# A change to a kernel

A Trainium2 kernel in raw Bass. Each change is traced through the code before it is run; then its result is given, and at the end why.

## The inputs

From the reference program:

~~~python
kernel_name = 'mk_decoder_postln_d1_seqx_r8_ff77a2'
~~~

The reference program's inputs, by name, type and shape:

~~~text
x: float32 [128, 64, 128]
ctx_1024: float32 [128, 64, 128]
L0_attn_W_in: float32 [384, 128]
L0_attn_W_out: float32 [128, 128]
L0_attn_ln_g: float32 [128]
L0_attn_ln_b: float32 [128]
L0_xattn_ln1_g: float32 [128]
L0_xattn_ln1_b: float32 [128]
L0_xattn_ln2_g: float32 [128]
L0_xattn_ln2_b: float32 [128]
L0_xattn_Wq: float32 [128, 1024]
L0_xattn_Wkv: float32 [128, 2048]
L0_xattn_Wo: float32 [1024, 128]
L0_ffn_W1: float32 [8, 128, 512]
L0_ffn_b1: float32 [8, 512]
L0_ffn_W2: float32 [8, 512, 128]
L0_ffn_b2: float32 [8, 128]
L0_ffn_Wg: float32 [128, 8]
L0_ffn_bg: float32 [8]
~~~

## The kernel

This version passes the check below. Parts that the changes do not touch are left out, as marked.

~~~python
import concourse.bass as bass
from concourse import mybir
from contextlib import ExitStack
FFN_ROWS = 256
def ffn_tiles(tokens, experts):
    most = (2 * tokens + experts * (FFN_ROWS - 1)) // FFN_ROWS
    return -(-most // 8) * 8
def decoder_layer(nc, x, ctx_in, w_in, w_out, ln_g, ln_b, ln1_g, ln1_b, ln2_g, ln2_b,
                  w_q, w_kv, w_o, expert_w, w_g, b_g, rot_cos, rot_sin, batch_of, eye,
                  before, expert_ids, region_base, row_ids, tile_ids, x_rows, y_rows, out):
    F32 = mybir.dt.float32
    BF16 = mybir.dt.bfloat16
# ... lines 13 to 17 left out
    B, S, D = x.shape
    P = 128
# ... lines 20 to 22 left out
    HD = 64
    H = w_q.shape[1] // HD
    HH = H // 2
# ... lines 26 to 32 left out
    E = w_g.shape[1]
# ... lines 34 to 36 left out
    T = FFN_ROWS
    TB = T // P
    CAP = N + T
# ... lines 40 to 44 left out
    QS_SCALE = 1.0 / HD ** 0.5
# ... lines 46 to 49 left out
    with ctx:
# ... lines 51 to 54 left out
        def sem(name):
            return ctx.enter_context(nc.semaphore(name))
# ... lines 57 to 69 left out
        score_hi = sb("score_hi", [P, H, D], F32R)
        score_lo = sb("score_lo", [P, H, D], F32R)
        value_w = sb("value_w", [P, H, D])
        win_raw = sb("win_raw", [P, 3, D])
        wout_raw = sb("wout_raw", [P, D])
        wq_raw = sb("wq_raw", [P, H * HD])
        wkv_raw = sb("wkv_raw", [P, 2 * H * HD])
        wo_raw = sb("wo_raw", [P, H // 2, D])
        wqT = sb("wqT", [P, H // 2, D])
        wkT = sb("wkT", [P, H // 2, D])
        wvT = sb("wvT", [P, H // 2, D])
# ... lines 81 to 84 left out
        mv_in = sb("mv_in", [P, 2, 2, 2])
# ... lines 86 to 110 left out
        u_sb = sb("u_sb", [P, 2, 2 * BT, H, S])
        tT = sb("tT", [P, 2, H, P])
# ... lines 113 to 177 left out
        f_x_upper = wq_raw[:].rearrange("p (n t) -> p n t", t=T)[:, 0:2]
        f_w_upper = wkT[:].rearrange("p (q c) d -> p q (c d)", q=2)
        f_xT_hi, f_xT_lo = (w[:].rearrange("p q l s -> p q (l s)") for w in (lT_hi, lT_lo))
        f_w1_hi, f_w1_lo = (w[:].rearrange("p (q h) d -> p q (h d)", q=H // FC)[:, 0:2] for w in (score_hi, score_lo))
        f_h = wkv_raw[:].rearrange("p (q c t) -> p q c t", q=2, t=T)
        f_yb = wqT[:, 0:2 * TB].rearrange("p (q b) d -> p q b d", q=2)
        f_y = wvT[:].rearrange("p (q b) d -> p q b d", q=RING)
# ... lines 185 to 198 left out
        ps_t = pb("ps_t")
        ps_u = pb("ps_u")
        ps_o = pb("ps_o")
# ... lines 202 to 204 left out
        def chain_bank(j):
            return ps_o if j < FILL and j % 2 else ps_a
# ... lines 207 to 220 left out
        F_XT = [ps_o[:, 0:T], ps_a[:, 0:T]]
        F_H = [ps_s, [ps_pT, ps_b]]
        F_Y = [ps_t[:, 0:TB * D], ps_u[:, 0:TB * D]]
        def KVT(j):
            return (ps_pT if 2 <= j < 4 else ps_u)[:, 0:BT * P]
        def U_BANK(n):
            return ps_t if n < 8 and n % 2 else ps_u
        s_norm = sem("s_norm")
        s_rot = sem("s_rot")
        s_lat = sem("s_lat")
        s_gate = sem("s_gate")
        s_place = sem("s_place")
# ... lines 233 to 239 stand in the diff
        prep_ps = sem("prep_ps")
        prep_act = sem("prep_act")
        prep_dve = sem("prep_dve")
        x_in = [sem(f"x_in{q}") for q in range(X_RING)]
        c_in = [sem(f"c_in{q}") for q in range(X_RING)]
        names = """in_stats in_moments in_eps in_rstd x_hat_done c_hat_done xT_ps xnT_done qkv_ps qkv_done sq_done
        qk_eps qk_rstd rot_turned rot_cosed rot_done kvp_done pick_done at_ps yT_done wo_ps
        neg_top_done g_lat_set kv_ps z1_done z1_stats z1_moments z1_eps z1_rstd x1_done l_hat_done
        kv_done kvT_ps kvT_done lT_done u_ps u_done s_ps max_done exp_done inv_done p_done pT_ps pT_done
        t_ps t_done o_ps z2_done z2_stats z2_moments z2_eps z2_rstd x2_done
        x2T_ps x2T_done gate_ps logits_done gexp_done top_done top_at_done den_i_done
        weight_done atf_done picked_done mask_done seen_done rows_kept rids_kept rank_ps pos_all_done pos_sel_done pos_f_done
        pos_done pad_ready cnt_ps tab tab_base tab_ready f_xT_ps f_x_upper_done f_xT_done f_w_upper_done f_w1_hi_done f_w1_lo_done f_h_ps f_h_done f_y_ps f_yb_done f_id_done f_y_done
        e_sum_done e_z_done e_stats e_moments e_eps e_rstd e_nm_done e_out_done""".split()
        (in_stats, in_moments, in_eps, in_rstd, x_hat_done, c_hat_done, xT_ps, xnT_done, qkv_ps, qkv_done, sq_done,
         qk_eps, qk_rstd, rot_turned, rot_cosed, rot_done, kvp_done, pick_done, at_ps, yT_done, wo_ps,
         neg_top_done, g_lat_set, kv_ps, z1_done, z1_stats, z1_moments, z1_eps, z1_rstd, x1_done, l_hat_done,
         kv_done, kvT_ps, kvT_done, lT_done, u_ps, u_done, s_ps, max_done, exp_done, inv_done,
# ... lines 258 to 262 left out
         e_moments, e_eps, e_rstd, e_nm_done, e_out_done) = [sem(n) for n in names]
        s_out = [sem("s_out0"), sem("s_out1")]
        x_routed = [sem("x_routed0"), sem("x_routed1")]
        pad_filled = sem("pad_filled")
        f_in = [sem(f"f_in{q}") for q in range(RING)]
        fw_in = [sem(f"fw_in{q}") for q in range(W_RING)]
        y_routed = [sem(f"y_routed{q}") for q in range(RING)]
        e_in = [sem(f"e_in{q}") for q in range(RING)]
        def count(n):
            return max(n, 0) if isinstance(n, int) else n
# ... lines 273 to 291 left out
            return not isinstance(t, int) or 0 <= t + lag < NT
        def unit_on(t, k):
            return not isinstance(t, int) or 0 <= 4 * t + k < UNITS * NT
        def pair_on(t, p):
            return on(t, 2 - p)
        def one(t):
            return bass.ds(t, 1)
        banks = [ps_s[0], ps_s[1], ps_pT, ps_b, ps_t]
        BANKS = len(banks)
        def turned_jobs(raw, lo, dst):
            return [("t", [raw[:, lo + (4 * g + c) * P:lo + (4 * g + c + 1) * P] for c in range(4)],
                     dst[:, 4 * g:4 * g + 4].rearrange("p c d -> p (c d)")) for g in range(2)]
# ... lines 304 to 314 stand in the diff
            return prep_act, ACT_JOBS.index(at) + 1
        block = ctx.enter_context(nc.Block())
        @block.sync
        def _(sp):
            def load(j):
                q = j % X_RING
                sp.wait_ge(z1_done, count(j - (X_RING - 1)))
                sp.wait_ge(c_hat_done, count(j - (X_RING - 1)))
                sp.dma_start(x_raw[:, q:q + 1, :], x_t[one(j), :, :].rearrange("t p d -> p t d")).then_inc(x_in[q], 16)
# ... lines 324 to 335 stand in the diff
            sp.dma_start(tids[:], tile_ids).then_inc(s_place, 16)
            sp.wait_ge(pad_ready, 2)
            pad_rows = pad_row[:].rearrange("p (o d) -> p o d", o=1).to_broadcast([P, TB, ROW])
            sp.dma_start(x_rows[E * CAP:E * CAP + T, :].rearrange("(b p) d -> p b d", p=P), pad_rows).then_inc(pad_filled, 16)
            load(4)
            load(5)
            def period(t, c):
                if on(t, 6):
                    load(t + 6)
            periods(sp, period)
            sp.wait_ge(tab_ready, 1)
            for e in range(E // 2):
                at = sp.value_load(pad_i[0:1, e:e + 1], min_val=0, max_val=E * CAP - T)
                sp.dma_start(x_rows[bass.ds(at, T), :].rearrange("(b p) d -> p b d", p=P), pad_rows).then_inc(pad_filled, 16)
            AHEAD = 3
            def weights(i, q):
                e = sp.value_load(exw_i[0:1, bass.ds(i, 1)], min_val=0, max_val=E - 1)
                sp.wait_ge(f_y_ps, count(i - (W_RING - 1)))
                settle(sp)
                sp.wait_ge(f_yb_done, count(i - (W_RING - 1)))
                settle(sp)
                sp.dma_start(f_w[q].rearrange("p (o f) -> p o f", o=1),
                             expert_w[bass.ds(e, 1), :, :].rearrange("e p f -> p e f")).then_inc(fw_in[q], 16)
            def ffn(i, q):
                base = sp.value_load(base_i[0:1, bass.ds(i, 1)], min_val=0, max_val=E * CAP)
                sp.wait_ge(f_y_done, count(TB * i - TB * (RING - 1)))
                settle(sp)
                sp.wait_ge(f_id_done, count(i - (RING - 1)))
                settle(sp)
                sp.dma_start(f_x[:, q % RING], x_rows[bass.ds(base, T), :].rearrange("(p b) d -> p b d", p=P)).then_inc(f_in[q % RING], 16)
                if not isinstance(i, int) or i + AHEAD < NF:
                    weights(i + AHEAD, (q + AHEAD) % W_RING)
            sp.wait_ge(tab_ready, 2)
            for i in range(AHEAD):
                weights(i, i)
            for s in x_routed:
                sp.wait_ge(s, 16 * NT)
            sp.wait_ge(pad_filled, 16 * (E + 1))
            rolled_turns(sp, NF, ffn, W_RING, W_RING)
            for s in y_routed:
                sp.wait_ge(s, 16 * TB * (NF // RING))
            def last_in(g, q):
                sp.wait_ge(e_sum_done, count(g - (RING - 1)))
                sp.wait_ge(e_z_done, count(g - (RING - 1)))
                sp.dma_start(e_y[:, q].rearrange("p s c d -> p (s c) d"),
# ... lines 381 to 383 left out
            for q in range(2):
                sp.wait_ge(s_out[q], 16 * (NZ // 2))
        @block.gpsimd
        def _(pool):
# ... lines 388 to 395 left out
            for dst, src in ((g_ctx, ln1_g), (b_ctx, ln1_b), (g_lat, ln2_g), (b_lat, ln2_b)):
                pool.dma_start(dst[:], src.rearrange("(p o) -> p o", o=1)).then_inc(s_lat, 16)
# ... lines 398 to 404 left out
            def scale(t, k):
                n, sl = t * 4 + k, k % 2
                pool.wait_ge(inv_done, n + 1)
                pool.wait_ge(pT_ps, count(n - 1))
# ... lines 409 to 422 left out
            def in_rstds(j):
                q = j % 2
                rstd(mv_in[:, q, :, 1], ve_in[:, q], rs_in[:, q], eps_ln, in_moments, 2 * j + 2, in_eps, in_rstd, j)
# ... lines 426 to 428 left out
            def qk_rstds(j):
                q = j % 2
                rstd(ss_qk[:, q], se_qk[:, q], rs_qk[:, q], eps_l2, sq_done, 2 * j + 2, qk_eps, qk_rstd, j)
            def ctx_hat(j):
                q = j % 2
                pool.wait_ge(in_rstd, j + 1)
                pool.wait_ge(kvT_ps, count(j - 1))
                nc.gpsimd.tensor_scalar(c_hat[:, q], c_raw[:, j % X_RING], mv_in[:, q, 1, 0:1], rs_in[:, q, 1:2],
                                        ALU.subtract, ALU.mult).then_inc(c_hat_done, 1)
# ... lines 438 to 442 left out
            def period(t, c):
                p = c % 2
                for k in range(UNITS):
# ... lines 446 to 449 left out
                    if k == 0 and on(t, 5):
                        in_rstds(t + 5)
                    if k == 0 and on(t, 4):
                        z1_rstds(t + 4)
                    if k == 1 and on(t, 5):
                        ctx_hat(t + 5)
                    if k == 1 and on(t, 4):
                        latent_hat(t + 4)
                    if k == 2 and on(t, 5):
                        qk_rstds(t + 5)
                    if k == 3 and on(t, -4):
                        route(t - 4, p, 0)
                    if k == 1 and on(t, -5):
                        route(t - 5, 1 - p, 1)
            pool.wait_ge(half_set, 7)
            in_rstds(0)
            in_rstds(1)
# ... lines 467 to 484 stand in the diff
            latent_hat(3)
            ctx_hat(4)
            qk_rstds(4)
            periods(pool, period)
            def ffn(i, q):
                pool.wait_ge(f_y_done, TB * (i + 1))
                settle(pool)
                pool.wait_ge(f_id_done, i + 1)
                for b in range(TB):
                    settle(pool)
                    pool.indirect_dma_start(
# ... lines 496 to 498 left out
            def last(g, q):
                if not isinstance(g, int) or g < NZ:
                    pool.wait_ge(e_in[q], (g + (RING - q)) * (16 // RING))
                    pool.wait_ge(e_out_done, count(ZT * g - ZT * (RING - 1)))
# ... lines 503 to 505 left out
                    o = (q - 1) % RING
                    rstd(e_mv[:, o, :, 1], e_ve[:, o], e_rs[:, o], eps_out, e_moments, ZT * g, e_eps, e_rstd, g - 1)
            turns(NZ, last, RING)
            last(NZ, 0)
        @block.scalar
        def _(act):
            act.dma_start(win_raw[:], w_in.rearrange("(c p) d -> p c d", p=P)).then_inc(s_win, 16)
            act.dma_start(wout_raw[:], w_out).then_inc(s_win, 16)
            act.dma_start(gcol[:], ln_g.rearrange("(p o) -> p o", o=1)).then_inc(s_norm, 16)
            act.dma_start(bcol[:], ln_b.rearrange("(p o) -> p o", o=1)).then_inc(s_norm, 16)
            act.dma_start(cosb[:], rot_cos).then_inc(s_rot, 16)
            act.dma_start(sinb[:], rot_sin).then_inc(s_rot, 16)
# ... lines 518 to 524 stand in the diff
                    nc.scalar.activation(woutT[:], bank[:, 3 * D:4 * D], ACT.Copy, scale=0.5).then_inc(prep_act, 1)
                elif kind == "t":
                    nc.scalar.activation(dst, bank[:], ACT.Copy).then_inc(prep_act, 1)
                elif kind == "m":
                    nc.scalar.activation(heads_of(g, score_hi[:]), bank[:].rearrange("p (c d) -> p c d", c=4), ACT.Copy,
                                         scale=QS_SCALE).then_inc(prep_act, 1)
                else:
                    nc.scalar.activation(dst, bank[:].rearrange("p (c d) -> p c d", c=4), ACT.Copy).then_inc(prep_act, 1)
            def x_turned(j):
                act.wait_ge(xT_ps, j + 1)
                nc.scalar.activation(xnT[:, j % 2], A_XT(j), ACT.Identity, scale=gcol[:, 0:1],
                                     bias=bcol[:, 0:1]).then_inc(xnT_done, 1)
            def keep_qkv(j):
                q = j % 2
                act.wait_ge(qkv_ps, j + 1)
                act.wait_ge(sq_done, 2 * j)
                nc.scalar.activation(qkv[:, q], A_QKV(j), ACT.Copy).then_inc(qkv_done, 1)
                for i in range(2):
                    nc.scalar.activation(sq_junk[:, i], A_QKV(j)[:, i * D:(i + 1) * D], ACT.Square,
                                         accum_out=ss_qk[:, q, i:i + 1]).then_inc(sq_done, 1)
            def keep_kvT(j):
                own = j % 4
                act.wait_ge(kvT_ps, j + 1)
                l_part, c_part = (KVT(j)[:, i * P:(i + 1) * P].rearrange("p (b s) -> p b s", b=BT) for i in range(2))
                nc.scalar.activation(kvT[:, own, 0:4:2], l_part, ACT.Identity, scale=g_lat[:, 0:1],
                                     bias=b_lat[:, 0:1]).then_inc(kvT_done, 1)
                nc.scalar.activation(lT_hi[:, own // 2, own % 2], KVT(j)[:, 0:P], ACT.Identity, scale=g_lat[:, 0:1],
                                     bias=b_lat[:, 0:1]).then_inc(kvT_done, 1)
                nc.scalar.activation(kvT[:, own, 1:4:2], c_part, ACT.Identity, scale=g_ctx[:, 0:1],
                                     bias=b_ctx[:, 0:1]).then_inc(kvT_done, 1)
            def keep_rows(j):
                act.wait_ge(kv_ps, j + 1)
                act.wait_ge(t_ps, count(4 * (j - 3)))
                nc.scalar.activation(kv_rows[:, j % KV_RING], KV_BACK.rearrange("p (b d) -> p b d", b=BT),
                                     ACT.Copy).then_inc(kv_done, 1)
            def keep_u(n):
                h, pair = 2 * (n % 8), n // 8 % 2
                act.wait_ge(u_ps, n + 1)
                nc.scalar.activation(u_sb[:, pair, :, h:h + 2, :].rearrange("p n h s -> p h n s"),
                                     U_BANK(n)[:].rearrange("p (h n s) -> p h n s", h=2, s=S), ACT.Copy).then_inc(u_done, 1)
            def exps(t, k):
                n, sl = t * 4 + k, k % 2
                act.wait_ge(max_done, n + 1)
                act.wait_ge(p_done, count(n - 1))
# ... lines 569 to 572 left out
            def keep_t(t, k, p):
# ... lines 574 to 578 left out
                nc.scalar.activation(tT[:, pp, hf * HH:(hf + 1) * HH, b * S:(b + 1) * S],
                                     ps_t[:].rearrange("p (h q) -> p h q", q=S), ACT.Copy).then_inc(t_done, 1)
            def period(t, c):
                p = c % 2
                p3, p2, p1 = (p + 3) % 2, p, (p + 1) % 2
                for k in range(UNITS):
# ... lines 585 to 588 left out
                    if k == 2 and on(t, 5):
                        keep_qkv(t + 5)
                    if pair_on(t, p):
                        keep_u(4 * t + 8 + k)
                    if k == 1 and on(t, -3):
                        act.wait_ge(neg_top_done, t - 2)
                        nc.scalar.activation(gexp[:, p3], top[:, p3, 0:2], ACT.Exp, bias=neg_top[:, p3, 0:1],
                                             accum_out=den[:, p3, 0:1]).then_inc(gexp_done, 1)
                    if k == 3 and on(t, -2):
                        act.wait_ge(x2T_ps, t - 1)
                        nc.scalar.activation(x2T[:, p], B_XT, ACT.Copy).then_inc(x2T_done, 1)
                    if k and unit_on(t, k - 2):
                        keep_t(t, k, p)
                    if k == 1 and on(t, 5):
                        x_turned(t + 5)
                    if k == 3 and on(t, 4):
# ... lines 605 to 643 stand in the diff
            keep_kvT(3)
            periods(act, period)
            act.wait_ge(tab_ready, 1)
            act.wait_ge(pad_ready, 5)
            for e in range(E // 2, E):
                at = act.value_load(pad_i[0:1, e:e + 1], min_val=0, max_val=E * CAP - T)
                act.dma_start(x_rows[bass.ds(at, T), :].rearrange("(b p) d -> p b d", p=P),
                              pad_row[:].rearrange("p (o d) -> p o d", o=1).to_broadcast([P, TB, ROW])).then_inc(pad_filled, 16)
            def upper_weights(i, q):
                act.wait_ge(f_w_upper_done, i + 1)
                nc.scalar.activation(f_w1_hi[:, q % 2], f_w_upper[:, q % 2], ACT.Copy).then_inc(f_w1_hi_done, 1)
            def ffn(i, q):
                act.wait_ge(fw_in[q], (i + (W_RING - q)) * (16 // W_RING))
                for c in range(FC):
                    act.wait_ge(f_h_ps, i * (FC // 2) + (c // 2 + 1))
                    if c == 0:
                        act.wait_ge(f_y_ps, count(i - 1))
# ... lines 661 to 671 left out
                                         bias=e_nm[:, q, c:c + 1]).then_inc(e_out_done, 1)
                act.wait_ge(e_out_done, ZT * g + ZT)
                settle(act)
                act.dma_start(out_z[bass.ds(g * ZT, ZT), :, :].rearrange("t p d -> p t d"),
                              e_out[:, q % 2]).then_inc(s_out[q % 2], 16)
            turns(NZ, last, RING)
        @block.vector
        def _(dve):
            nc.vector.memset(pad_row[:, 0:D + 1], 0.0).then_inc(pad_ready, 1)
            nc.vector.memset(pad_row[:, D + 1:D + 2].bitcast(I32), 2 * N).then_inc(pad_ready, 1)
            nc.vector.memset(ones[:], 1.0).then_inc(pad_ready, 1)
            nc.vector.memset(ones_row[:], 1.0).then_inc(pad_ready, 1)
# ... lines 684 to 690 stand in the diff
                                                   heads_of(g, score_hi[:]).bitcast(F32), ALU.mult, ALU.subtract).then_inc(prep_dve, 1)
                    return
                dve.wait_ge(prep_ps, at + 1)
                if kind == "t":
                    nc.vector.tensor_copy(dst, bank[:]).then_inc(prep_dve, 1)
                else:
                    nc.vector.tensor_copy(dst, bank[:].rearrange("p (c d) -> p c d", c=4)).then_inc(prep_dve, 1)
            def in_sums(j):
                dve.wait_ge(x_in[j % X_RING], 16 * (j // X_RING + 1))
                settle(dve)
                nc.vector.bn_stats(st_in[:, j % 2, 0], x_raw[:, j % X_RING]).then_inc(in_stats, 1)
                dve.wait_ge(c_in[j % X_RING], 16 * (j // X_RING + 1))
# ... lines 703 to 708 left out
            def in_hats(j):
                dve.wait_ge(in_rstd, j + 1)
                nc.vector.tensor_scalar(x_hat[:, j % 2], x_raw[:, j % X_RING], mv_in[:, j % 2, 0, 0:1], rs_in[:, j % 2, 0:1],
                                        ALU.subtract, ALU.mult).then_inc(x_hat_done, 1)
# ... lines 713 to 736 left out
            def scale_queries(j):
                dve.wait_ge(at_ps, j + 1)
                for b in range(BT):
                    nc.vector.tensor_scalar(yT[:, j % 2, b * S:(b + 1) * S], A_QT(j)[:, b * S:(b + 1) * S],
                                            A_AT(j)[:, b:b + 1], None, ALU.mult).then_inc(yT_done, 1)
            def z1_sum(j):
                dve.wait_ge(wo_ps, j + 1)
                dve.wait_ge(qk_rstd, j + 1)
                nc.vector.scalar_tensor_tensor(z1[:, j % 2], A_O(j), rs_qk[:, j % 2, 0:1], x_raw[:, j % X_RING], ALU.mult, ALU.add).then_inc(z1_done, 1)
            def z1_sums(j):
                dve.wait_ge(z1_done, j + 1)
# ... lines 748 to 757 left out
            def split_latents(j):
                c3 = j % 4
                pair, l = c3 // 2, c3 % 2
                dve.wait_ge(kvT_done, 3 * j + 3)
                nc.vector.tensor_tensor(lT_lo[:, pair, l].rearrange("p (b s) -> p b s", s=S), kvT[:, c3, 0:4:2],
                                        lT_hi[:, pair, l].bitcast(F32).rearrange("p (b s) -> p b s", s=S),
                                        ALU.subtract).then_inc(lT_done, 1)
            def period(t, c):
                p = c % 2
                p3, p2, p1 = (p + 3) % 2, p, (p + 1) % 2
                def row_max(k):
                    n, sl = t * 4 + k, k % 2
                    dve.wait_ge(s_ps, n + 1)
                    dve.wait_ge(exp_done, count(n - 1))
# ... lines 772 to 777 left out
                def keep_pT(k):
                    m, ss = t * 4 + (k - 1), (k - 1) % 2
                    dve.wait_ge(pT_ps, m + 1)
                    dve.wait_ge(t_ps, count(m - 1))
                    nc.vector.tensor_copy(pT[:, ss], ps_pT[:]).then_inc(pT_done, 1)
                def z2_sum():
                    dve.wait_ge(o_ps, t - 1)
                    dve.wait_ge(x1_done, t - 1)
                    nc.vector.tensor_tensor(z2[:, p], ps_o[:, 0:D], rows[:, (t - 2) % ROWS_RING], ALU.add).then_inc(z2_done, 1)
# ... lines 787 to 854 left out
                if on(t, 3):
                    split_latents(t + 3)
# ... lines 857 to 868 left out
                    z2_mean()
                if on(t, 0):
                    inverse_sum(0)
                if unit_on(t, -1):
                    keep_pT(0)
                if on(t, -4):
                    route_rows()
                if on(t, 4):
                    z1_sum(t + 4)
                if on(t, -4):
                    seen_add()
                if on(t, 4):
# ... lines 881 to 886 stand in the diff
                    gate_logits()
                if on(t, -2):
                    x2_norm()
                if on(t, -3):
                    gate_top()
                if on(t, 5):
                    in_hats(t + 5)
                if on(t, -3):
                    gate_shift()
                if on(t, 0):
                    inverse_sum(1)
                if unit_on(t, 0):
                    keep_pT(1)
                if on(t, 4):
                    x1_norm(t + 4)
                if on(t, 0):
                    row_max(2)
                if on(t, -3):
                    gate_top_at()
                if on(t, 0):
                    inverse_sum(2)
                if unit_on(t, 1):
# ... lines 909 to 914 stand in the diff
                    gate_inverse()
                if on(t, 5):
                    rot_turn(t + 5)
                if on(t, -3):
                    gate_ids()
                if on(t, 5):
                    rot_cos_part(t + 5)
                if on(t, -3):
                    gate_picked()
                if on(t, 5):
                    rot_add(t + 5)
# ... lines 926 to 929 left out
                if on(t, 5):
                    pick_keys(t + 5)
                    kv_product(t + 5)
                if on(t, -4):
                    place_picked()
                if on(t, -4):
                    place_sum()
                if on(t, -3):
                    gate_mask()
                if on(t, -4):
                    place_int()
# ... lines 941 to 946 stand in the diff
            def rotate(j):
                rot_turn(j)
                rot_cos_part(j)
                rot_add(j)
            def pick(j):
                pick_keys(j)
                kv_product(j)
            def residual(j):
                z1_sum(j)
                z1_sums(j)
                z1_mean(j)
# ... lines 958 to 1001 stand in the diff
            dve.wait_ge(s_place, 64)
            nc.vector.tensor_copy(tri_bf[:], tri[:]).then_inc(pad_ready, 1)
            rotate(4)
            x1_norm(3)
            pick(4)
            split_latents(2)
            scale_queries(4)
            periods(dve, period)
            steps = [0]
            def then(ins):
                steps[0] += 1
# ... lines 1013 to 1037 left out
            def rowsT(i, q):
                dve.wait_ge(f_xT_ps, i + 1)
                dve.wait_ge(f_h_ps, count(i * (FC // 2) - FC // 2))
# ... lines 1041 to 1045 left out
            def split_weights(i, q):
                dve.wait_ge(fw_in[q], (i + (W_RING - q)) * (16 // W_RING))
                dve.wait_ge(f_w1_hi_done, count(i - 1))
                dve.wait_ge(f_h_ps, count(i * (FC // 2) - FC // 2))
# ... lines 1050 to 1053 left out
            def result(i, q):
                dve.wait_ge(f_y_ps, i + 1)
                dve.wait_ge(f_y_done, count(TB * i - TB))
# ... lines 1057 to 1075 left out
            def last(g, q):
                if not isinstance(g, int) or g < NZ:
                    dve.wait_ge(e_in[q], (g + (RING - q)) * (16 // RING))
                    settle(dve)
                    dve.wait_ge(e_out_done, count(ZT * g - ZT * (RING - 1)))
# ... lines 1081 to 1088 left out
                        dve.wait_ge(e_stats, g * ZT + (n + 1))
                        settle(dve)
                        nc.vector.bn_aggr(e_mv[:, q, c], e_st[:, q, c]).then_inc(e_moments, 1)
                if not isinstance(g, int) or g:
                    o = (q - 1) % RING
                    dve.wait_ge(e_rstd, g)
                    nc.vector.scalar_tensor_tensor(e_nm[:, o], e_mv[:, o, :, 0], -1.0, e_rs[:, o], ALU.mult, ALU.mult).then_inc(e_nm_done, 1)
            turns(NZ, last, RING)
            last(NZ, 0)
        @block.tensor
        def _(pe):
            pe.wait_ge(s_ident, 16)
# ... lines 1101 to 1120 stand in the diff
                        last = nc.tensor.transpose(o, what[c], ident[:])
                        continue
                    h = 8 * (what // 2) + 2 * c + what % 2
                    e = slice((h % 2) * HD, (h % 2 + 1) * HD)
                    if kind == "m":
                        last = nc.tensor.matmul(o, wqT[e, h // 2], wkT[e, h // 2], start=True, stop=True)
                    else:
                        last = nc.tensor.matmul(o, wvT[e, h // 2], wo_raw[e, h // 2], start=True, stop=True)
                last.then_inc(prep_ps, 1)
            def score(t, k, c):
                p = c % 2
                n, sl, b, hf = t * 4 + k, k % 2, k // 2, k % 2
                if k == 0:
                    pe.wait_ge(u_done, 4 * t + (8 - 4 * p))
                    pe.wait_ge(kvT_done, 3 * t + 3)
                pe.wait_ge(exp_done, count(n - 1))
                for j in range(UP):
                    h = hf * HH + 2 * j
                    last = nc.tensor.matmul(ps_s[sl][:, j * P:(j + 1) * P], u_sb[:, c // 2, BT * p + b, h:h + 2].rearrange("p h s -> p (h s)"),
# ... lines 1140 to 1145 stand in the diff
                if k == 2:
                    pe.wait_ge(t_done, 4 * t)
                lo, hi = ((0, 8), (8, 12), (12, 16))[k - 1]
                for h in range(lo, hi):
                    last = nc.tensor.matmul(ps_o[:, 0:D], tT[:, (p + 1) % 2, h], value_w[:, h],
                                            start=(h == 0), stop=(h == H - 1))
                if k == 3:
                    last.then_inc(o_ps, 1)
            def turn_probs(t, k):
                m, ss = t * 4 + (k - 1), (k - 1) % 2
                pe.wait_ge(p_done, m + 1)
                pe.wait_ge(pT_done, m)
# ... lines 1158 to 1160 left out
            def weigh(t, k, p):
# ... lines 1162 to 1166 left out
                nc.tensor.matmul(ps_t[:], kv_rows[:, m // 4 % KV_RING, b], pT[:, ss], start=True, stop=True).then_inc(t_ps, 1)
            def latents_part(n):
                pair = n // 8 % 2
                if n % 4 == 0:
                    tiles = min(n // 4 + 2, NT) if n >= 8 else 2
                    pe.wait_ge(lT_done, tiles)
                    pe.wait_ge(kvT_done, 3 * tiles)
                pe.wait_ge(u_done, n if n >= 8 else count(n - 1))
                l_hi = lT_hi[:, pair].rearrange("p l s -> p (l s)")
                l_lo = lT_lo[:, pair].rearrange("p l s -> p (l s)")
                for j in range(2):
                    h = 2 * (n % 8) + j
                    u = U_BANK(n)[:, j * 2 * P:(j + 1) * 2 * P]
                    nc.tensor.matmul(u, score_hi[:, h], l_hi, start=True, stop=False)
                    nc.tensor.matmul(u, score_hi[:, h], l_lo, start=False, stop=False)
                    last = nc.tensor.matmul(u, score_lo[:, h], l_hi, start=False, stop=True)
                last.then_inc(u_ps, 1)
            def turn_x(j):
                pe.wait_ge(x_hat_done, j + 1)
                pe.wait_ge(z1_done, count(j if j >= FILL else j - 1))
                nc.tensor.transpose(A_XT(j), x_hat[:, j % 2], ident[:]).then_inc(xT_ps, 1)
            def make_qkv(j):
                pe.wait_ge(xnT_done, j + 1)
                nc.tensor.matmul(A_QKV(j), xnT[:, j % 2], winT[:], start=True, stop=True).then_inc(qkv_ps, 1)
            def turn_queries(j):
                pe.wait_ge(kvp_done, j + 1)
                pe.wait_ge(pick_done, j + 1)
                nc.tensor.transpose(A_QT(j), qkv[:, j % 2, 0:D], ident[:])
                nc.tensor.matmul(A_AT(j), kv_prod[:, j % 2], k_pick[:, j % 2], start=True, stop=True).then_inc(at_ps, 1)
            def project(j):
                pe.wait_ge(yT_done, 2 * j + 2)
                nc.tensor.matmul(A_O(j), yT[:, j % 2], woutT[:], start=True, stop=True).then_inc(wo_ps, 1)
            def turn_latents(j):
                pe.wait_ge(l_hat_done, j + 1)
                pe.wait_ge(c_hat_done, j + 1)
                pe.wait_ge(kvT_done, 3 * j)
                nc.tensor.transpose(KVT(j)[:, 0:P], l_hat[:, j % 2], ident[:])
                last = nc.tensor.transpose(KVT(j)[:, P:2 * P], c_hat[:, j % 2], ident[:])
                last.then_inc(kvT_ps, 1)
# ... lines 1206 to 1211 left out
            def period(t, c):
                p = c % 2
                p3, p1 = (p + 3) % 2, (p + 1) % 2
                for k in range(UNITS):
                    if on(t, 0):
                        score(t, k, c)
                    if k == 0:
                        if unit_on(t, -2):
                            weigh(t, 0, p)
                        if pair_on(t, p):
                            latents_part(4 * t + 8)
                    if k == 2 and pair_on(t, p):
                        latents_part(4 * t + 8 + 2)
# ... lines 1225 to 1228 left out
                    if k == 0 and on(t, 4):
                        project(t + 4)
# ... lines 1231 to 1240 left out
                    if k == 3 and on(t, -2):
                        pe.wait_ge(x2_done, t - 1)
                        pe.wait_ge(pos_all_done, count(t - 3))
                        pe.wait_ge(kv_done, min(t + 3, NT))
                        nc.tensor.transpose(B_XT, rows[:, (t - 2) % ROWS_RING], ident[:]).then_inc(x2T_ps, 1)
                    if k == 2 and on(t, 5):
                        make_qkv(t + 5)
                    if k:
                        if k != 2 and pair_on(t, p):
                            latents_part(4 * t + 8 + k)
                        if unit_on(t, k - 2):
                            weigh(t, k, p)
                    if k == 1 and on(t, 5):
                        turn_x(t + 5)
                    if k == 1 and on(t, 2):
                        pe.wait_ge(logits_done, count(t - 2))
                        turn_rows_back(t + 2)
                    if k == 3 and on(t, 4):
                        pe.wait_ge(u_done, 4 * t + 12)
# ... lines 1260 to 1317 stand in the diff
            pe.wait_ge(pos_all_done, NT)
            pe.wait_ge(seen_done, NT + 1)
            nc.tensor.matmul(B_RANK, ones[:], seen[:, NT % 2], start=True, stop=True).then_inc(cnt_ps, 1)
            pe.wait_ge(tab, 1)
            def rowsT(i, q):
                pe.wait_ge(f_in[q % RING], (i + (RING - q % RING)) * (16 // RING))
                pe.wait_ge(f_xT_done, count(2 * i - 2))
                for b in range(TB):
                    last = nc.tensor.transpose(F_XT[q % 2][:, b * P:(b + 1) * P], f_x[:, q % RING, b, 0:D], ident[:])
                last.then_inc(f_xT_ps, 1)
            def hidden(i, q):
                pe.wait_ge(fw_in[q], (i + (W_RING - q)) * (16 // W_RING))
# ... lines 1330 to 1332 left out
                pe.wait_ge(f_h_done, count(i * FC - FC))
# ... lines 1334 to 1341 left out
            def result(i, q):
                pe.wait_ge(f_h_done, i * FC + FC)
                pe.wait_ge(f_yb_done, count(i - 1))
# ... lines 1345 to 1358 left out
_ARGS = {
    "x": "x", "ctx_in": "ctx_1024", "w_in": "L0_attn_W_in", "w_out": "L0_attn_W_out", "ln_g": "L0_attn_ln_g",
    "ln_b": "L0_attn_ln_b", "ln1_g": "L0_xattn_ln1_g", "ln1_b": "L0_xattn_ln1_b", "ln2_g": "L0_xattn_ln2_g",
    "ln2_b": "L0_xattn_ln2_b", "w_q": "L0_xattn_Wq", "w_kv": "L0_xattn_Wkv", "w_o": "L0_xattn_Wo",
# ... lines 1363 to 1419 left out
~~~

## The check

Each version is built for the chip and then run in the instruction-level simulator with its race detector on. The run must end, and the outputs must be finite and agree with the reference within bounds. A version can fail by a data race, a semaphore race, a deadlock, NaN or inf, wrong values, a read of memory that it has not written, or a refusal by the build. The simulator fills memory that was never written with NaN and refuses most reads of bytes that still belong to an earlier tile. The race detector takes semaphore waits and drains, with what follows from them, as order. Queue order serves between TensorE's matmuls and transposes, except in the row-tile case below; on another engine it does not order a compute instruction's write after an earlier compute instruction's read, whatever the distance. It also counts as data races, when nothing orders them, two engines on one PSUM bank and 32-partition quadrant, reads included; two matmuls from different row tiles of one tiling mode into one bank and quadrant; and two Pool instructions in which different Q7 cores both read or both write the same 16 partitions, the cores being counted from each operand's start partition. A wait on an engine's compute instruction covers its earlier compute instructions. Most reads of SBUF or PSUM bytes last written under another tensor's name are refused, padding included.

## Change 1, to the kernel above

~~~diff
--- before.py
+++ after.py
@@ -233,7 +233,8 @@
         s_ident = sem("s_ident")
         s_win = sem("s_win")
         s_wq = sem("s_wq")
-        s_wkv = sem("s_wkv")
+        s_wk = sem("s_wk")
+        s_wv = sem("s_wv")
         s_wo = sem("s_wo")
         half_set = sem("half_set")
         win_kept = sem("win_kept")
@@ -304,11 +305,17 @@
         def heads_of(g, w):
             return w.rearrange("p (c r) d -> p c r d", r=2)[:, 4 * (g // 2):4 * (g // 2) + 4, g % 2]
         jobs = [("in", [win_raw[:, c] for c in range(3)] + [wout_raw[:]], None)]
-        jobs += turned_jobs(wq_raw, 0, wqT) + turned_jobs(wkv_raw, 0, wkT) + turned_jobs(wkv_raw, H * HD, wvT)
-        TURNED = len(jobs)
-        jobs += [("m", g, None) for g in range(4)] + [("v", g, heads_of(g, value_w[:])) for g in range(4)]
-        ACT_JOBS = [0, 2, 4, 6, 7, 8, 9, 10, 11, 13]
-        DVE_JOBS = [1, 3, 5, 7, 8, 9, 10, 12, 14]
+        jobs += turned_jobs(wq_raw, 0, wqT) + turned_jobs(wkv_raw, 0, wkT)
+        jobs += [("m", g, None) for g in range(4)]
+        EARLY = len(jobs)
+        jobs += turned_jobs(wkv_raw, H * HD, wvT)
+        jobs += [("v", g, heads_of(g, value_w[:])) for g in range(4)]
+        ACT_JOBS = [0, 2, 4, 5, 6, 7, 8, 9, 11, 13]
+        DVE_JOBS = [1, 3, 5, 6, 7, 8, 10, 12, 14]
+        def job_bank(at):
+            if at < EARLY:
+                return banks[at % BANKS]
+            return ps_t if at == EARLY + 1 else ps_o
         def prep_kept(at):
             if at in DVE_JOBS:
                 return prep_dve, DVE_JOBS.index(at) + 1
@@ -324,12 +331,13 @@
                 sp.dma_start(c_raw[:, q:q + 1, :], ctx_t[one(j), :, :].rearrange("t p d -> p t d")).then_inc(c_in[q], 16)
             sp.dma_start(ident[:], eye).then_inc(s_ident, 16)
             load(0)
+            load(1)
             sp.dma_start(wq_raw[:], w_q).then_inc(s_wq, 16)
-            load(1)
-            sp.dma_start(wkv_raw[:], w_kv).then_inc(s_wkv, 16)
-            sp.dma_start(wo_raw[:], w_o.rearrange("(c p) n -> p c n", p=P)).then_inc(s_wo, 16)
+            sp.dma_start(wkv_raw[:, 0:H * HD], w_kv[:, 0:H * HD]).then_inc(s_wk, 16)
             load(2)
             load(3)
+            sp.dma_start(wkv_raw[:, H * HD:2 * H * HD], w_kv[:, H * HD:2 * H * HD]).then_inc(s_wv, 16)
+            sp.dma_start(wo_raw[:], w_o.rearrange("(c p) n -> p c n", p=P)).then_inc(s_wo, 16)
             sp.dma_start(tri[:], before).then_inc(s_place, 16)
             sp.dma_start(eids[:], expert_ids).then_inc(s_place, 16)
             sp.dma_start(rbase[:], region_base).then_inc(s_place, 16)
@@ -467,18 +475,18 @@
             ctx_hat(0)
             ctx_hat(1)
             qk_rstds(0)
+            in_rstds(2)
             qk_rstds(1)
-            in_rstds(2)
             z1_rstds(0)
             latent_hat(0)
             z1_rstds(1)
             latent_hat(1)
             in_rstds(3)
+            ctx_hat(2)
             qk_rstds(2)
-            ctx_hat(2)
             ctx_hat(3)
+            qk_rstds(3)
             z1_rstds(2)
-            qk_rstds(3)
             latent_hat(2)
             in_rstds(4)
             z1_rstds(3)
@@ -518,7 +526,7 @@
             act.dma_start(member[:], batch_of).then_inc(s_rot, 16)
             def keep_prepared(at):
                 kind, g, dst = jobs[at]
-                bank = banks[at % BANKS]
+                bank = job_bank(at)
                 act.wait_ge(prep_ps, at + 1)
                 if kind == "in":
                     nc.scalar.activation(winT[:], bank[:, 0:3 * D], ACT.Copy).then_inc(win_kept, 1)
@@ -605,39 +613,38 @@
                         keep_kvT(t + 4)
                     if k == 1 and on(t, 2):
                         keep_rows(t + 2)
+                    if t == 0 and k != 2:
+                        keep_prepared((EARLY, EARLY + 2, None, EARLY + 4)[k])
             keep_prepared(0)
             act.wait_ge(s_norm, 32)
             x_turned(0)
-            keep_prepared(2)
             x_turned(1)
             keep_qkv(0)
+            keep_qkv(1)
+            keep_prepared(2)
             keep_prepared(4)
-            keep_qkv(1)
+            act.wait_ge(s_lat, 64)
+            act.wait_ge(g_lat_set, 1)
+            keep_prepared(5)
+            keep_kvT(0)
             keep_prepared(6)
+            keep_kvT(1)
+            x_turned(2)
             keep_prepared(7)
-            keep_prepared(8)
-            x_turned(2)
-            keep_prepared(9)
             keep_qkv(2)
             x_turned(3)
-            keep_prepared(10)
-            act.wait_ge(s_lat, 64)
-            act.wait_ge(g_lat_set, 1)
-            keep_kvT(0)
-            keep_prepared(11)
+            keep_prepared(8)
             keep_qkv(3)
-            keep_kvT(1)
-            keep_prepared(13)
             keep_u(0)
             keep_rows(0)
             keep_u(1)
+            keep_u(2)
             keep_rows(1)
-            keep_u(2)
-            x_turned(4)
             keep_u(3)
             keep_u(4)
+            x_turned(4)
+            keep_u(5)
             keep_qkv(4)
-            keep_u(5)
             keep_kvT(2)
             keep_u(6)
             keep_u(7)
@@ -684,7 +691,7 @@
             nc.vector.memset(seen[:, 0], 0.0).then_inc(seen_done, 1)
             def keep_prepared(at):
                 kind, g, dst = jobs[at]
-                bank = banks[at % BANKS]
+                bank = job_bank(at)
                 if kind == "m":
                     dve.wait_ge(prep_act, ACT_JOBS.index(at) + 1)
                     nc.vector.scalar_tensor_tensor(heads_of(g, score_lo[:]), bank[:].rearrange("p (c d) -> p c d", c=4), QS_SCALE,
@@ -881,6 +888,8 @@
                     z1_sums(t + 4)
                 if on(t, 4):
                     z1_mean(t + 4)
+                if t < 2:
+                    keep_prepared(EARLY + 5 if t else EARLY + 1)
                 if on(t, 0):
                     row_max(1)
                 if on(t, -3):
@@ -909,6 +918,8 @@
                     keep_pT(2)
                 if on(t, -4):
                     place_all()
+                if t == 0:
+                    keep_prepared(EARLY + 3)
                 if on(t, 0):
                     row_max(3)
                 if on(t, -3):
@@ -941,6 +952,7 @@
                 if on(t, 5):
                     scale_queries(t + 5)
             def stats(j):
+                dve.wait_ge(c_hat_done, count(j - 1))
                 in_sums(j)
                 in_mean(j, 0)
                 in_mean(j, 1)
@@ -958,44 +970,41 @@
             stats(0)
             stats(1)
             in_hats(0)
-            keep_prepared(1)
             in_hats(1)
             dve.wait_ge(s_lat, 64)
             nc.vector.tensor_scalar(g_lat[:], g_lat[:], (1 + EPS_LN) ** -0.5, None, ALU.mult).then_inc(g_lat_set, 1)
-            keep_prepared(3)
             dve.wait_ge(s_rot, 48)
             rotate(0)
-            keep_prepared(5)
+            keep_prepared(1)
+            stats(2)
             pick(0)
             rotate(1)
             scale_queries(0)
-            stats(2)
             pick(1)
             residual(0)
-            keep_prepared(7)
+            keep_prepared(3)
             scale_queries(1)
-            in_hats(2)
             x1_norm(0)
             residual(1)
-            keep_prepared(8)
+            keep_prepared(5)
             stats(3)
+            in_hats(2)
             x1_norm(1)
+            keep_prepared(6)
+            split_latents(0)
             in_hats(3)
             rotate(2)
-            keep_prepared(9)
+            keep_prepared(7)
+            split_latents(1)
             pick(2)
-            keep_prepared(10)
-            split_latents(0)
+            keep_prepared(8)
             rotate(3)
             scale_queries(2)
-            keep_prepared(12)
-            split_latents(1)
-            keep_prepared(14)
+            pick(3)
             residual(2)
-            pick(3)
             stats(4)
+            scale_queries(3)
             x1_norm(2)
-            scale_queries(3)
             in_hats(4)
             residual(3)
             dve.wait_ge(s_gate, 32)
@@ -1101,20 +1110,27 @@
             pe.wait_ge(s_win, 32)
             def prepare(at):
                 kind, what, _ = jobs[at]
-                bank = banks[at % BANKS]
+                bank = job_bank(at)
                 if at == 1:
                     pe.wait_ge(s_wq, 16)
                 if at == 3:
-                    pe.wait_ge(s_wkv, 16)
-                if at == TURNED:
+                    pe.wait_ge(s_wk, 16)
+                if at == 5:
                     for kept in range(1, 5):
                         pe.wait_ge(*prep_kept(kept))
-                if at == TURNED + 4:
-                    pe.wait_ge(*prep_kept(5))
-                    pe.wait_ge(*prep_kept(6))
+                if BANKS <= at < EARLY:
+                    pe.wait_ge(*prep_kept(at - BANKS))
+                if at == EARLY:
+                    pe.wait_ge(s_wv, 16)
+                    pe.wait_ge(z1_done, 4)
+                if at == EARLY + 1:
+                    pe.wait_ge(u_done, 8)
+                if at == EARLY + 2:
                     pe.wait_ge(s_wo, 16)
-                if at >= BANKS:
-                    pe.wait_ge(*prep_kept(at - BANKS))
+                    pe.wait_ge(*prep_kept(EARLY))
+                    pe.wait_ge(*prep_kept(EARLY + 1))
+                if at > EARLY + 2:
+                    pe.wait_ge(*prep_kept(at - 1))
                 for c in range(4):
                     o = bank[:, c * P:(c + 1) * P]
                     if kind in ("in", "t"):
@@ -1140,6 +1156,9 @@
                                             kvT[:, c, 2 * b:2 * b + 2], start=True, stop=True)
                 last.then_inc(s_ps, 1)
             def out_part(t, k, p):
+                if t == 1 and k == 1:
+                    pe.wait_ge(*prep_kept(len(jobs) - 2))
+                    pe.wait_ge(*prep_kept(len(jobs) - 1))
                 if k == 1:
                     pe.wait_ge(t_done, 4 * t - 1)
                     pe.wait_ge(z2_done, t - 1)
@@ -1260,58 +1279,59 @@
                         turn_latents(t + 4)
                     if k == 3 and on(t, 5):
                         turn_queries(t + 5)
+                    if t == 0 and k == 0:
+                        prepare(EARLY)
+                        prepare(EARLY + 1)
+                    if t == 0 and k:
+                        prepare(EARLY + 1 + k)
+                    if t == 1 and k == 0:
+                        prepare(EARLY + 5)
             prepare(0)
             turn_x(0)
-            prepare(1)
+            turn_x(1)
             pe.wait_ge(win_kept, 1)
             make_qkv(0)
+            make_qkv(1)
+            prepare(1)
+            turn_queries(0)
             prepare(2)
-            turn_x(1)
-            prepare(3)
-            make_qkv(1)
-            prepare(4)
-            prepare(5)
-            prepare(6)
-            turn_queries(0)
-            prepare(7)
             turn_queries(1)
             pe.wait_ge(prep_act, 1)
             project(0)
-            prepare(8)
+            prepare(3)
             project(1)
-            prepare(9)
+            prepare(4)
+            prepare(5)
+            turn_latents(0)
+            prepare(6)
+            turn_latents(1)
             turn_x(2)
+            prepare(7)
             make_qkv(2)
             turn_x(3)
-            prepare(10)
-            turn_latents(0)
-            prepare(11)
+            prepare(8)
             make_qkv(3)
-            turn_queries(2)
-            turn_latents(1)
-            prepare(12)
-            prepare(13)
-            project(2)
-            prepare(14)
-            turn_queries(3)
-            for kept in range(TURNED, len(jobs)):
+            for kept in range(5, EARLY):
                 pe.wait_ge(*prep_kept(kept))
             latents_part(0)
             turn_rows_back(0)
             latents_part(1)
-            project(3)
+            turn_queries(2)
             latents_part(2)
             turn_rows_back(1)
+            latents_part(3)
+            project(2)
+            turn_queries(3)
+            latents_part(4)
+            project(3)
             turn_x(4)
-            latents_part(3)
+            latents_part(5)
             make_qkv(4)
-            latents_part(4)
             turn_latents(2)
-            latents_part(5)
             latents_part(6)
+            latents_part(7)
+            turn_latents(3)
             turn_queries(4)
-            turn_latents(3)
-            latents_part(7)
             pe.wait_ge(s_gate, 32)
             pe.wait_ge(pad_ready, 5)
             periods(pe, period)
~~~

### Trace

1. The hunks, in order:
 - `s_wkv` is split into `s_wk` and `s_wv`.
 - Jobs are renumbered: 0 "in", 1-2 q, 3-4 k, 5-8 "m", `EARLY` = 9, 9-10 wvT turns, 11-14 "v". `job_bank` sends 0-8 to `banks[at % 5]`, 9 and 11-14 to `ps_o`, 10 to `ps_t`.
 - SP: `wkv_raw` is loaded in two halves, after a reordering of the loads.
 - Pool: rstd/hat order changes.
 - ACT: the prologue order changes; jobs 9, 11, 13 go into period 0.
 - DVE: 10 and 12 go into period 0, 14 into period 1; `stats` gains a `c_hat_done` wait.
 - PE: new waits in `prepare`, two waits in `out_part`, jobs 9-13 in period 0, 14 in period 1, a new prologue order.

2. Job counters. ACT keeps 0, 2, 4, 5, 6, 7, 8, then at t=0 `(EARLY, EARLY + 2, None, EARLY + 4)[k]` = 9, 11, 13; this is `ACT_JOBS` in order. DVE keeps 1, 3, 5, 6, 7, 8, then 10, 12, and 14 at t=1; this is `DVE_JOBS`. PE prepares 0..8, then 9, 10 (k=0), 11, 12, 13 (k=1..3), 14 (t=1, k=0), so `prep_ps, at + 1` counts correctly. `prep_kept(13)` is prep_act 10, `prep_kept(14)` is prep_dve 9.

3. Loads. Jobs 3-4 read columns 0:H*HD after `s_wk` 16; jobs 9-10 read the upper half after `s_wv` 16; jobs 11-14 read `wo_raw` after `s_wo` 16. Each semaphore has one DMA, so 16 means that transfer landed. Each DMA's source and destination slices have the same shape.

4. Banks of jobs 5-8. Job 5 waits for kept 1..4, which covers wqT and wkT and, ACT job 4 following job 0, `ps_s[0]`. Jobs 6, 7, 8 wait for kept 1, 2, 3 on `ps_s[1]`, `ps_pT`, `ps_b`. Do the two readers of an "m" bank finish before reuse? DVE waits `prep_act` before its read and PE waits for DVE, so both are covered. `for kept in range(5, EARLY)` precedes `latents_part(0)`: score_hi and score_lo are complete, and `ps_t` (job 4) was freed at job 5.

5. Row tiles. In "m" and "v" jobs `h % 2` equals `what % 2`, so one job stays in one row half, and consecutive jobs alternate halves. Jobs 11-14 share `ps_o`; could 11 and 12 collide? `if at > EARLY + 2: pe.wait_ge(*prep_kept(at - 1))` makes each wait until its predecessor was copied out, hence complete. Jobs 5-8 use four different banks.

6. `ps_o` at job 9. Its prologue user is the odd chain j=1, 3. `pe.wait_ge(z1_done, 4)` waits for the last read, `z1_sum(3)`. The value of `FILL` is left out; j=5 would be dangerous if it lay in `ps_o`. However, `project(5)` in period 1 k=0 and `out_part` from period 1 k=1 would already share the bank without a z1 wait in the printed waits, so the printed code fits `FILL` at most 5, and `turn_x(5)` uses `ps_a`. After job 14, `out_part` at t=1, k=1 waits for kept 13 and 14 before its first write. These waits also cover ACT job 11 and DVE job 12, so `value_w` is fully written.

7. `ps_t` at job 10. `U_BANK` uses it for odd n up to 7; `u_done` 8 covers those reads. The next writer is `weigh` at t=0, k=2, since `unit_on(0, -1)` is false. Job 11, at the end of k=1, waits for kept 10. The bank is free before `weigh`.

8. Prologue deadlock, traced on all engines. PE's `turn_queries(0)` needs `pick(0)`; DVE reaches it after `keep_prepared(1)` (PE has prepared 1) and `stats(2)`, whose `c_hat_done` 1 comes from Pool's first `ctx_hat`. Pool's early `in_rstds(2)` needs in_moments 6 from that same `stats(2)`, which does not need Pool's later work. `project(0)`, job 3 and `project(1)` feed `residual(0)`, `keep_prepared(3)`, `residual(1)`. Job 5 waits for kept 3, already passed by DVE. ACT's `keep_kvT(0)` follows job 5, and PE turns latents 0 after job 5. `turn_x(2)` needs `in_hats(2)`, after `stats(3)` with c_hat_done 2; `turn_x(3)` needs `in_hats(3)`, after job 6 and `split_latents(0)`. None points backward.

9. Late prologue. PE: part 0, rows back 0, part 1, `turn_queries(2)`, part 2, rows back 1, part 3, `project(2)`, `turn_queries(3)`, part 4, `project(3)`, `turn_x(4)`. ACT keeps u0, rows0, u1, u2, rows1, u3, u4, x4, u5. Part 4 waits u_done 3, part 5 waits 4, part 6 waits 5, part 7 waits 6; each is available. DVE's `pick(3)` follows `scale_queries(2)`, and PE offers at_ps 3 first. `residual(2)` needs qk_rstd 3; Pool's `ctx_hat(2)` before it needs kvT_ps 1, long met. `stats(4)` needs load 4 and c_hat_done 3. No cycle appears.

10. Reused two-slot buffers. `in_mean(2)` overwrites `mv_in[0]`, read by Pool's `ctx_hat(0)`: the new `count(j - 1)` gives 1, which closes it. Pool's `in_rstds(2)` overwrites `rs_in[0]`, read by its own `ctx_hat(0)`; queue order is not enough, but c_hat_done 1 → DVE → in_moments 6 → Pool orders it. DVE's `in_hats(0)` is earlier than in_moments 6. Trips 3 and 4 use c_hat_done 2 and 3. For j=5 in period 0, `residual(3)` waited qk_rstd 4, which Pool issues after `ctx_hat(3)`.

11. `qkv`, `ss_qk`, `rs_qk`. `keep_qkv(2)` waits qkv_ps 3, behind `turn_x(2)` with z1_done 1 and x_hat_done 3, hence behind `pick(0)`, `turn_queries(0)` and `qk_rstds(0)`. j=3 and 4 follow by z1_done 2 and at least 3. `kv_prod` slots are freed by the at_ps waits of `scale_queries`. The lines ordering the `Square` reads before `turn_queries` are left out; the reordering removes no printed wait that supplied that order.

12. Period 0. DVE's `keep_prepared(10)` follows z1 work needing `project(4)`, both in PE's k=0, whose end waits only z1_done 4 and u_done 8. PE's k=1 `turn_x(5)` needs `in_hats(5)`, after `row_max(1)`, whose score PE has issued. Job 12 is prepared at the end of k=2; DVE takes it after `keep_pT(2)`, before `row_max(3)`. Job 13 waits for it. `scale_queries(5)` needs `turn_queries(5)`, before job 13. At t=1 job 14 needs ACT's 13; DVE takes it before `row_max(1)`, and PE waits for it only in k=1. No cycle. `t < 2` compares like the existing `j < FILL` and `n < 8`, on indices built from t.

13. Nothing fails. The riskiest access is the "v" series in `ps_o` and `value_w` during the periods; the z1_done 4 wait, the per-job `prep_kept(at - 1)` and the two waits in `out_part` close it. The residual risk lies in left-out waits. Forecast: it passes.

Verdict before the run: it passes the check (chance of passing: 80 in 100).

### Result

The version passed the check. It also gave the right result on a Trainium2 chip.

## Why change 1 passed

A near version failed with a data race:

~~~text
RaceCondition: Single-core race (core 0)
WRITE(mv_in) without proper synchronization with prior op READ(mv_in) which is Pool instruction #23, but this WRITE is only synchronized with Pool instructions through #22.
Prior Instruction I-1447 :  PL TensorScalarPtr wait:S[kvT_ps]>=0 out=[dt.float32@c_hat_set:[[256, 128], [1, 128]]] in=[dt.float32@c_raw_set:[[512, 128], [1, 128]], dt.float32@mv_in_set+2:[[8, 128], [1, 1]], dt.float32@rs_in_set+1:[[4, 128], [1, 1]]] op0=AluOpType.subtract reverse0=False op1=AluOpType.mult reverse1=False apply_transpose=False is_tensor_scalar_addr=False is_scalar_tensor_tensor=False is_tensor_tensor_scan=False negate_second_output=False  update:S[c_hat_done]++1
[cut]
~~~

From that version to this one:

~~~diff
--- before.py
+++ after.py
@@ -953,4 +953,5 @@
                     scale_queries(t + 5)
             def stats(j):
+                dve.wait_ge(c_hat_done, count(j - 1))
                 in_sums(j)
                 in_mean(j, 0)
~~~

The easiest place to break is `mv_in`, which has two slots. `ctx_hat(0)` on Pool reads `mv_in[:, q, 1, 0:1]` with `q = 0`, and `stats(2)` on DVE rewrites that slot through `in_mean(2, ...)`. The change moves `stats(2)` ahead of `pick(0)`, `rotate(1)` and `scale_queries(0)`, and adds `dve.wait_ge(c_hat_done, count(j - 1))` at the head of `stats`. For j=2 the wait is for 1, the completion of `ctx_hat(0)`; j=3 and j=4 wait for 2 and 3.

The near version differs only in lacking that wait. Its message names a write of `mv_in` against Pool's earlier read, I-1447. That read has `mv_in_set+2`, `rs_in_set+1`, `kvT_ps` at 0 and an increment of `c_hat_done`: this is `ctx_hat` in slot 0 with j=0, since j=2 would wait for 1. The write is not named; likely it is `in_mean(2, 1)`.

The deciding rule, that a semaphore path must order a later write after another engine's read, comes from the message and the stated check. In the old order a wait inside `pick(0)` on a later Pool result likely protected the slot; those lines are left out. The new jobs in `ps_o` and `ps_t` are closed by the `z1_done`, `u_done` and `prep_kept` waits.

The trace in hindsight. The forecast was right. Step 10 decided it: it found the slot-0 overwrite, named `count(j - 1)` as 1, and carried the order on to `rs_in` through `in_moments` 6; those numbers recount. The near version's message confirms that this wait is needed. Step 12 is false in "whose end waits only z1_done 4 and u_done 8": job 9 also waits for `s_wv` at 16, a load that depends on none of that work, so the absence of a cycle stands. Step 6 rested on an inference about `FILL`, and step 11 on left-out lines for the `Square` reads. The passing run found neither a race nor a deadlock in the places those steps left open.

To carry over. When a prologue is reordered so that a producer's next trip runs earlier, check for each two-slot buffer that some wait still covers the other engine's last read of that slot, since a wait between the old positions may have ordered it.
